# A change to a kernel

A Trainium2 kernel in raw Bass for eight cores. Each change is traced through the code before it is run; then its result is given, and at the end why.

## The inputs

From the reference program:

~~~python
kernel_name = 'mk_recurrent_d2_jaxref_r8_a1a90c'
~~~

The reference program's inputs, by name, type and shape, before any split over the cores:

~~~text
L0_attn_x: float32 [4, 1024, 128]
L0_attn_g1: float32 [128]
L0_attn_b1: float32 [128]
L0_attn_Wqkv_a: float32 [128, 384]
L0_attn_bqkv_a: float32 [384]
L0_attn_Wp_a: float32 [128, 128]
L0_attn_bp_a: float32 [128]
L0_attn_Wqkv_s: float32 [128, 384]
L0_attn_bqkv_s: float32 [384]
L0_attn_Wo_s: float32 [128, 128]
L0_attn_bo_s: float32 [128]
L0_attn_Wo: float32 [128, 128]
L0_attn_bo: float32 [128]
L0_attn_gm: float32 [128]
L0_attn_bm: float32 [128]
L0_attn_W1: float32 [128, 512]
L0_attn_b1m: float32 [512]
L0_attn_W2: float32 [512, 128]
L0_attn_b2m: float32 [128]
L0_ffn_W_fc: float32 [512, 128]
L0_ffn_ln_w: float32 [512]
L0_ffn_ln_b: float32 [512]
L0_ffn_W_proj: float32 [128, 512]
L1_attn_wq: float32 [1024, 128]
L1_attn_wk: float32 [1024, 128]
L1_attn_wv: float32 [1024, 128]
L1_attn_wo: float32 [128, 1024]
L1_ffn_w_gate: float32 [352, 128]
L1_ffn_w_up: float32 [352, 128]
L1_ffn_w_down: float32 [128, 352]
~~~

## The kernel

This version passes the check below. Parts that the changes do not touch are left out, as marked.

~~~python
from contextlib import ExitStack
import numpy as np
import concourse.bass as bass
from concourse import mybir
F32 = mybir.dt.float32
F32R = mybir.dt.float32r
BF16 = mybir.dt.bfloat16
I32 = mybir.dt.int32
ALU = mybir.AluOpType
ACT = mybir.ActivationFunctionType
X = mybir.AxisListType.X
NB, L, C = 1, 1024, 128
NCORES, NSEQ = 8, 4
P = 128
T = L // P
H0, E0 = 16, 8
# ... lines 17 to 19 left out
FF, FB = 512, 4
FI = 352
QB = 16
WIN_SCALE = float(np.float32(1) / np.sqrt(np.float32(E0)))
L1_SCALE = float(E1) ** -0.5
NEG = -1e30
LN_EPS = 1e-5
# ... lines 27 to 29 left out
W_QKVA, W_QKVS, W_PA, W_OS, W_O, W_1, W_2, W_FC, W_PROJ = 0, 384, 768, 896, 1024, 1152, 1664, 2176, 2688
W_N = 3200
V_G1, V_B1, V_BQA, V_BKA, V_BQS, V_BKS, V_BPA, V_BOS, V_GM, V_BM, V_B1M, V_LNW, V_LNB = (
    0, 1, 2, 3, 4, 5, 6, 7, 8, 9, 10, 14, 18)
V_N = 22
R_BV, R_BO, R_B2 = 0, 256, 384
R_N = 512
JOBS = (
    [("xaT", "a", 0), ("ka", "v", 1), ("qa", "v", 2), ("ks", "a", 3)]
    + [(f"KT{t}", "av"[t % 2], t) for t in range(4)]
# ... lines 40 to 55 stand in the diff
    def __call__(self, b, count):
        return self.sem, b * self.per_seq + (self.before + count)
TQ = T // 2
# ... lines 59 to 64 left out
NPAIR = H1 // 2
# ... lines 66 to 93 left out
VPAD = 24 + 32 * H0
RING = ring_order()
RING_AT = {use: at for at, use in enumerate(RING)}
RING_BANKS = (4, 5, 7)
T_ORDER = ((0, 1, 2, 4, 3), (1, 2, 0, 4, 3))
# ... lines 99 to 104 stand in the diff
            return ctx.enter_context(nc.sbuf_tensor(name, shape, dt))
        def sem(name):
            return ctx.enter_context(nc.semaphore(name))
        def sig(name, per_seq, before=0):
            return Signal(sem(name), per_seq, before)
        cst = sb("cst", [P, C_N])
        vec = sb("vec", [P, V_N])
        row = sb("row", [P, R_N])
        ident = cst[:, C_ID:C_ID + P]
# ... lines 114 to 118 left out
        sel = [cst[:, C_SELA:C_SELA + P], cst[:, C_SELB:C_SELB + P]]
        neg = sb("neg", [P, P])
        mhalf = sb("mhalf", [P, T])
# ... lines 122 to 125 left out
        bsum = sb("bsum", [P, 1])
# ... lines 127 to 130 left out
        xs = sb("xs", [P, T, C])
        xn = sb("xn", [P, T, C])
        xa = sb("xa", [P, T, C])
        tmp = sb("tmp", [P, T, C])
        st = sb("st", [P, 8, T])
        hst = sb("hst", [P, 5, T])
        xnT = sb("xnT", [P, L])
        xaT = sb("xaT", [P, L])
        wdT = xaT[:, TQ * P:TQ * P + 3 * P].rearrange("p (k n) -> p k n", k=3)
        sumT = sb("sumT", [P, L])
        x1 = sb("x1", [P, T, C])
        s0 = sb("s0", [P, T, C])
        gate = sb("gate", [P, T, C])
        xc = sumT[:, :].rearrange("p (t c) -> p t c", t=T)
# ... lines 145 to 174 left out
        with ExitStack() as layer0:
# ... lines 176 to 190 left out
            rdenT, qf, kf, z0, z1, z2, z3, zfree, ktok_, state_ = (work[:, k * L:(k + 1) * L] for k in range(10))
            ktok, state = (w.rearrange("p (t c) -> p t c", t=T) for w in (ktok_, state_))
            val = sb0("val", [P, T, 2 * C])
            winT = sb0("winT", [P, L])
            linT = sb0("linT", [P, L])
# ... lines 196 to 198 left out
            lin_rd = z3[:, :].rearrange("p (t h e) -> p t h e", t=T, e=E0)
            own_p = own_p + [linT[:, 0:GH * P].rearrange("p (j r) -> p j r", j=GH)]
        if True:
# ... lines 202 to 206 left out
            wqkT = sb1("wqkT", [P, 2, NPAIR, P])
# ... lines 208 to 220 left out
        oT = [hw_flat[:, k * 512:(k + 1) * 512] for k in range(2)] \
            + [w.rearrange("p t c -> p (t c)") for w in (xs[:, 0:TQ, :], xs[:, TQ:T, :])]
        rdT, xqT = (hw_flat[:, k * 512:(k + 1) * 512] for k in range(2, 4))
        xnq = xa[:, TQ:T, :]
        xdq = xa[:, 0:TQ, :]
        x1q = s0[:, 0:TQ, :]
        pair = [ctx.enter_context(nc.psum_tensor(f"pair{i}", [P, 2, 512], F32)) for i in range(4)]
        def flat(k):
# ... lines 229 to 240 stand in the diff
        row_in = sem("row_in")
        wts_in = sem("wts_in")
# ... lines 243 to 249 left out
        pool_const = sem("pool_const")
        filled = sig("filled", len(JOBS))
# ... lines 252 to 260 stand in the diff
        den_in = sig("denominator_products", 1)
        state_step = sig("state_step", T - 1)
# ... lines 263 to 273 left out
        kv_out = sig("kv_products", 2)
# ... lines 275 to 294 left out
        den_rec = sig("denominators_inverted", 1)
        den_wide = sig("denominators_spread", 1)
        rdl_full = sig("lin_rden_transposed", 2)
        rdl_out = sig("lin_rdenT_ready", 2)
# ... lines 299 to 306 stand in the diff
        g_full = sem("g_filled")
        g_ready = sem("g_ready")
# ... lines 309 to 335 left out
        fp4_abs = sem("fp4_abs_sign")
# ... lines 337 to 344 left out
        def drained(eng, b, name):
            k = JOB[name]
            eng.wait_ge(*(by_v if JOBS[k][1] == "v" else by_a)(b, drained_count(k)))
# ... lines 348 to 385 left out
        def _(sp):
            sp.dma_start(xs[:, :, :], x.rearrange("(t p) c -> p t c", p=P)).then_inc(x_in.sem, 16)
            sp.dma_start(wts[:, W_PA:W_N], wtab[:, W_PA:W_N]).then_inc(wts_in, 16)
# ... lines 389 to 394 left out
            drained(sp, 0, "QT3")
            sp.dma_start(hw[:, :, :, :], head_w).then_inc(hw_in, 16)
            sp.wait_ge(xb_ready.sem, 1)
            drained(sp, 0, "xnT")
# ... lines 399 to 401 left out
            sp.dma_start(xn[:, 6:8, :].rearrange("p t c -> p (t c)"), w_down[:, 0:2 * P]).then_inc(wstage_in, 16)
# ... lines 403 to 407 left out
        def _(pool):
            pool.memset(mhalf[:, :], -0.5).then_inc(pool_const, 1)
# ... lines 410 to 414 left out
            pool.wait_ge(pool_const, 5)
# ... lines 416 to 421 stand in the diff
            pool.tensor_scalar(wq, wq, WIN_SCALE, 0.0, ALU.mult, ALU.add).then_inc(wq_scaled, 1)
            rstd(0, 1, st[:, 5, :], st[:, 4, :])
            pool.wait_ge(set_v, 8)
            for k, w in enumerate((W_FC, W_PROJ)):
                m = wts[:, w:w + FF]
                above, below = ((linT, sumT)[k][:, n * FF:(n + 1) * FF] for n in range(2))
# ... lines 428 to 431 left out
            for b in range(NB):
                pool.wait_ge(row_in, 16)
                drained(pool, b, "xaT")
                pool.tensor_tensor(xa[:, :, :], xn[:, :, :], row[:, R_BO:R_BO + C].unsqueeze(1)
                                   .broadcast_to([P, T, C]), ALU.add).then_inc(xb_ready.sem, 1)
# ... lines 437 to 444 left out
                def pad_values(n):
                    if n == 0:
                        drained(pool, b, "v1")
# ... lines 448 to 454 left out
                def win_mask(u):
# ... lines 456 to 459 left out
                        pool.wait_ge(*win_pv(b, (u - 6) // 4 + 1))
# ... lines 461 to 470 stand in the diff
                def lin_values(n):
                    if n < 5:
                        pool.wait_ge(*win_pv(b, T - 1 if n < 2 else T))
                    else:
                        pool.wait_ge(*lin_pv(b, n - 4))
                    pool.tensor_copy(pad_heads(lin_pad[n % 5]), val[:, n, C:2 * C].rearrange("p (h e) -> p h e", e=E0))\
                        .then_inc(lin_padded.sem, 1)
                def lin_mask(n):
                    pool.wait_ge(*lin_raw(b, n + 1))
                    to = am[(4 * n + 3) % 8]
# ... lines 481 to 511 stand in the diff
                    fown[0] += 1
                    ins.then_inc(f_own, 1)
                    pool.wait_ge(f_own, fown[0])
                def own_blocks(dst, src):
                    flink(pool.tensor_scalar(tmp[:, 0:TQ, :], src[:, 0::2, :], pick[0], None, ALU.mult))
                    flink(pool.tensor_scalar(tmp[:, TQ:T, :], src[:, 1::2, :], pick[1], None, ALU.mult))
# ... lines 518 to 520 left out
                def fp4_step(part, n):
# ... lines 522 to 524 left out
                    b3 = lambda ap: ap.rearrange("p (n q) -> p n q", q=QB)
                    scale = lambda k: qsc[:, k, part * nb:part * nb + size // QB].unsqueeze(2)\
                        .broadcast_to([P, size // QB, QB])
                    if n == 0:
                        pool.wait_ge(fp4_abs, 2 * (part + 1))
# ... lines 530 to 535 left out
                    elif n < FP4_STEPS - 1:
# ... lines 537 to 543 left out
                        elif op == "step":
                            flink(pool.tensor_tensor(fy_, fy_, fz1[:, 0:size], ALU.add))
                        else:
                            flink(pool.tensor_scalar((fz0 if n == 3 else fz1)[:, 0:size], fa_, op, None, ALU.is_gt))
                    else:
                        dst = wdq if part == 0 else (
# ... lines 550 to 560 stand in the diff
                own_blocks(x1q, x1).then_inc(x1q_ready, 1)
# ... lines 562 to 565 left out
        def _(act):
            act.dma_start(vec[:, :], vtab).then_inc(vec_in, 16)
            act.dma_start(cst[:, :], ctab).then_inc(cst_in, 16)
            act.dma_start(wts[:, 0:W_PA], wtab[:, 0:W_PA]).then_inc(qkv_in, 16)
# ... lines 570 to 572 left out
            for dst, src, n in ((ident_b, C_ID, P), (causal_b, C_CAUS, 2 * P)):
                act.activation(dst[:, :], cst[:, src:src + n], ACT.Copy).then_inc(set_a, 1)
# ... lines 575 to 577 left out
            for k, reps_of in enumerate(((0, 1), (2, 3), (0, 2), (1, 3))):
                to = pick_rep[:, k, :, :].rearrange("p t (g r e) -> p t g r e", r=4, e=E0)
                for rep in reps_of:
                    act.activation(to[:, :, :, rep, :], id4, ACT.Copy).then_inc(reps, 1)
            for k, w in enumerate((W_FC, W_PROJ)):
                act.activation(gate[:, 4 * k:4 * k + 4, :].rearrange("p t c -> p (t c)"), wts[:, w:w + FF], ACT.Abs,
                               accum_out=rsum[:, k:k + 1]).then_inc(abs_sums, 1)
            act.wait_ge(set_v, 5)
            for b in range(NB):
                def full(name):
                    act.wait_ge(*filled(b, JOB[name] + 1))
                full("xaT")
                act.activation(xaT[:, :], jflat("xaT"), ACT.Identity, bias=vec[:, V_B1:V_B1 + 1],
                               scale=vec[:, V_G1:V_G1 + 1]).then_inc(by_a.sem, 1)
                def features(job, neg_part, pos_part, bias, minus_bias, scale):
# ... lines 593 to 595 left out
                    act.activation(pos_part[:, :], jflat(job), ACT.Relu, bias=bias, scale=scale).then_inc(by_a.sem, 1)
# ... lines 597 to 617 left out
                def win_exps(u):
# ... lines 619 to 622 left out
                    for j in range(GH):
                        h = GH * (u % 4) + j
                        ins = act.activation(pr[u % 3][:, j, :], S[:, j, P:2 * P], ACT.Exp,
                                             bias=nmx[:, u % 4, j:j + 1], accum_out=den[:, u // 4 % 2, h:h + 1])
                    ins.then_inc(win_exp.sem, 1)
                def win_rdenT(n):
# ... lines 629 to 631 left out
                    act.activation(rdT_w[:, :], bank(6)[:, 0:P], ACT.Copy).then_inc(win_rdT.sem, 1)
# ... lines 633 to 653 left out
                def lin_copy(n):
# ... lines 655 to 657 left out
                    elif n == 0:
# ... lines 659 to 704 stand in the diff
                    act.wait_ge(k_full, k_count(i, a))
                    act.activation(kT_hi[i % 2][:, a * 512:(a + 1) * 512], ring_bank("k", i, a), ACT.Copy)\
                       .then_inc(k_hi, 1)
                def q_hi_part(i):
                    act.wait_ge(q_full, i + 1)
                    act.activation(qT_hi[i % 2][:, :], ring_bank("q", i), ACT.Copy, scale=L1_SCALE).then_inc(q_hi, 1)
                def exp(i, n, h):
                    j = SLOTS[n]
                    act.wait_ge(s_max, (i * TQ + n) * 2 + h + 1)
                    act.activation(pb[2 * (i % 2) + h][:, P_AT[j]:P_AT[j] + WIDTH[j]], scores_of(j, h), ACT.Exp,
                                   bias=nm1[:, i % 2, h, j:j + 1], accum_out=dn1[:, i % 2, h, j:j + 1]).then_inc(s_exp, 1)
                def pt_part(p, g):
# ... lines 717 to 720 left out
                    act.activation(pt[n % NPT][0], ring_bank("t", p, g, 0), ACT.Copy).then_inc(t_a, 1)
# ... lines 722 to 725 left out
                def rdenT_part(p):
# ... lines 727 to 729 left out
                    act.activation(rdT, ring_bank("rd", p), ACT.Copy).then_inc(rT_ready, 1)
                def fp4_parts(part):
                    act.wait_ge(fp4_done, part)
                    if part == 1:
                        src, size = xnq.rearrange("p t n -> p (t n)"), TQ * C
                        act.wait_ge(xnq_ready, 1)
                    else:
                        src, size = hh[:, (part - 2) * 2:(part - 1) * 2, :].rearrange("p t n -> p (t n)"), HALF
                        act.wait_ge(x_by_v, 2 * (part - 1))
                    act.activation(fa[:, 0:size], src, ACT.Abs).then_inc(fp4_abs, 1)
# ... lines 740 to 814 left out
        def _(dve):
            own = [0]
            def bc(ap, n):
                return ap.unsqueeze(2).broadcast_to([P, ap.shape[1], n])
# ... lines 819 to 837 left out
            def center(link, b, k, src):
                for step in range(5):
                    center_step(link, src, step)
                dve.wait_ge(*rstd_out(b, k + 1))
# ... lines 842 to 880 left out
            for b in range(NB):
                own[0] = 0
                def link(ins):
                    own[0] += 1
                    ins.then_inc(v_own, 1)
                    dve.wait_ge(v_own, setup_steps + own[0])
                def full(name):
                    dve.wait_ge(*filled(b, JOB[name] + 1))
# ... lines 889 to 907 left out
                dve.tensor_copy(xnT[:, :], jflat("xnT")).then_inc(by_v.sem, 1)
# ... lines 909 to 947 left out
                for n in range(T + 1):
# ... lines 949 to 960 left out
                    if n == 6:
                        dve.wait_ge(*den_full(b, 1))
                        dve.tensor_scalar(z1[:, 0:P], bank(6)[:, 0:P], 1e-6, None, ALU.add).then_inc(den_out.sem, 1)
# ... lines 964 to 972 left out
                    if n == 6:
                        dve.wait_ge(*den_out(b, 1))
                        dve.reciprocal(z1[:, P:2 * P], z1[:, 0:P]).then_inc(den_rec.sem, 1)
# ... lines 976 to 983 left out
                def lin_norm(n):
# ... lines 985 to 988 left out
                    dve.tensor_tensor(linT[:, at], bank(6 + n % 2)[:, 0:P], rdenT[:, at], ALU.mult).then_inc(lin_out.sem, 1)
                for n in range(T + 1):
# ... lines 991 to 994 left out
                        lin_norm(n - 1)
# ... lines 996 to 1031 stand in the diff
                    dve.tensor_tensor(kT_lo[i % 2][:, at], ring_bank("k", i, a), kT_hi[i % 2][:, at], ALU.subtract)\
                       .then_inc(k_lo, 1)
# ... lines 1034 to 1037 left out
                def row_max(i, n, h):
                    j = SLOTS[n]
                    dve.wait_ge(s_full, (i * TQ + n) * 2 + h + 1)
                    dve.tensor_reduce(nm1[:, i % 2, h, j:j + 1], scores_of(j, h), X, ALU.max, negate=True).then_inc(s_max, 1)
                def row_rden(p):
# ... lines 1043 to 1046 left out
                    dve.tensor_copy(rd_wide, rd1[:, :, :].rearrange("p h j -> p j h").unsqueeze(3)
                                    .broadcast_to([P, TQ, 2, E1])).then_inc(r_ready, 1)
# ... lines 1049 to 1054 left out
                def out_part(p):
# ... lines 1056 to 1059 left out
                    dve.tensor_tensor(oT[p % 4], bank(6), rdT, ALU.mult).then_inc(o_ready, 1)
# ... lines 1061 to 1132 left out
                last = ring_bank("out", 1).rearrange("p (t c) -> p t c", t=TQ)
                link(dve.tensor_tensor(tmp[:, 0:TQ, :], last, gate[:, 0:TQ, :], ALU.mult))
                dve.tensor_tensor(xdq, tmp[:, 0:TQ, :], resid, ALU.add).then_inc(ready, 1)
        @block.tensor
        def _(pe):
            def mm(o, lhsT, rhs, start=True, stop=True, **kw):
                return pe.matmul(o, lhsT, rhs, start=start, stop=stop, **kw)
            pe.wait_ge(cst_in, 16)
            pe.wait_ge(pool_const, 5)
            pe.wait_ge(abs_sums, 2)
# ... lines 1143 to 1150 stand in the diff
                def transpose_tiles(name, src):
                    begin(name)
                    for t in range(T):
                        ins = pe.transpose(jtiles(name)[:, t, :], src[:, t, :], ident)
                    end(ins)
                def wide(name, lhsT, rhs):
                    begin(name)
                    for a in range(2):
                        ins = mm(jflat(name)[:, a * 512:(a + 1) * 512], lhsT, rhs[:, a * 512:(a + 1) * 512])
                    end(ins)
                pe.wait_ge(*xn_ready(b, 2))
                transpose_tiles("xaT", xa)
                drained(pe, b, "xaT")
# ... lines 1164 to 1177 left out
                drained(pe, b, "ka")
# ... lines 1179 to 1181 left out
                drained(pe, b, "qa")
                for t in range(4):
                    replicate(f"QT{t}", t, 0, qa_hi, qa_lo)
                transpose_tiles("xnT", xn)
# ... lines 1186 to 1299 left out
                def lin_values(n):
                    o = bank(6 + n % 2)
                    if n == 0:
                        pe.wait_ge(*rdl_out(b, 2))
                    elif n == 1:
                        pe.wait_ge(*win_out(b, T))
                    else:
                        pe.wait_ge(*lin_out(b, n - 1))
                    if n == 1:
                        pe.wait_ge(*state_step(b, T - 1))
                    if n:
                        mm(o[:, 0:P], state[:, n, :], qf[:, n * P:(n + 1) * P], stop=False, skip_group_check=True)
                    pe.wait_ge(*lin_padded(b, n + 1))
                    pe.wait_ge(*lin_am(b, 3 * n + 3))
                    pe.wait_ge(*lin_own(b, n + 1))
                    for j in range(GH):
                        for g in range(4):
                            ins = mm(o[32 * g:32 * g + 32, 0:P], pad_window(lin_pad[n % 5], GH * g + j),
                                     am[(4 * n + g) % 8][:, j, :], start=(n == 0 and j == 0), stop=(j == GH - 1),
                                     skip_group_check=True)
                    ins.then_inc(lin_pv.sem, 1)
                def hidden(t):
                    if t >= 2:
                        pe.wait_ge(*fc_gelu(b, t - 1))
                    elif t == 0:
# ... lines 1325 to 1330 stand in the diff
                    for t in range(2 * n, min(2 * n + 2, T)):
# ... lines 1332 to 1391 stand in the diff
                    return ring_bank(*use)
                def proj_k(i, a):
                    mm(take("k", i, a), wqkT[:, 1, i, :], xnT[:, a * 512:(a + 1) * 512]).then_inc(k_full, 1)
                def proj_q(i):
                    mm(take("q", i), wqkT[:, 0, i, :], xqT).then_inc(q_full, 1)
                def scores(i, *slots):
# ... lines 1398 to 1470 left out
                def ffn(name):
# ... lines 1472 to 1490 left out
                    elif name[0] in "gu":
# ... lines 1492 to 1494 left out
                        ins = mm(o[:, 0:FI], xaT[:, t * P:(t + 1) * P], wgT[:, "gu".index(name[0]), :])
                    else:
                        k = int(name[3])
                        n = min(P, FI - k * P)
                        pe.wait_ge(fp4_done, 4)
# ... lines 1500 to 1512 stand in the diff
                for i in range(NPAIR + 2):
# ... lines 1514 to 1590 left out
        tri, full = (f > p) * np.float32(NEG), np.full((P, P), np.float32(NEG))
# ... lines 1592 to 1612 left out
~~~

## The check

Each version is built for the chip and then run in the instruction-level simulator with its race detector on. The run must end, and the outputs must be finite and agree with the reference within bounds. A version can fail by a data race, a semaphore race, a deadlock, NaN or inf, wrong values, a read of memory that it has not written, or a refusal by the build. The simulator fills memory that was never written with NaN and refuses most reads of bytes that still belong to an earlier tile. The race detector takes semaphore waits and drains, with what follows from them, as order. Queue order serves between TensorE's matmuls and transposes, except in the row-tile case below; on another engine it does not order a compute instruction's write after an earlier compute instruction's read, whatever the distance. It also counts as data races, when nothing orders them, two engines on one PSUM bank and 32-partition quadrant, reads included; two matmuls from different row tiles of one tiling mode into one bank and quadrant; and two Pool instructions in which different Q7 cores both read or both write the same 16 partitions, the cores being counted from each operand's start partition. A wait on an engine's compute instruction covers its earlier compute instructions. Most reads of SBUF or PSUM bytes last written under another tensor's name are refused, padding included.

## Change 1, to the kernel above

~~~diff
--- before.py
+++ after.py
@@ -40,16 +40,23 @@
     + [("qs", "a", 0)]
     + [(f"QT{t}", "av"[t % 2], (t + 1) % 4) for t in range(4)]
     + [("xnT", "v", 1), ("v0", "v", 3), ("v1", "v", 2),
-     ("sumT", "a", 0), ("fT_0", "a", 1), ("mixed", "v", 2), ("fT_1", "a", 3), ("fT_2", "a", 0), ("fT_3", "a", 1),
-     ("ffn", "a", 3), ("hT", "a", 2)]
-    + [(f"w1_{f}", "a", (0, 1, 3, 2)[f]) for f in range(FB)] + [("mlp", "v", 0)]
-    + [("x1T", "v", 2)]
+     ("sumT0", "a", "b4"), ("mixed0", "v", "b0"), ("sumT1", "a", "b5")]
+    + [("fT_00", "a", "b1"), ("fT_10", "a", "b2"), ("mixed1", "v", "b3"), ("fT_20", "a", "b6"), ("fT_30", "a", "b7")]
+    + [(f"fT_{f}1", "a", ("b1", "b2", "b6", "b7")[f]) for f in range(FB)]
+    + [("ffn0", "a", "b4"), ("ffn1", "a", "b5"), ("hT0", "a", "b0"), ("hT1", "a", "b3")]
+    + [(f"w1_{f}0", "a", ("b1", "b2", "b6", "b7")[f]) for f in range(FB)]
+    + [(f"w1_{f}1", "a", ("b4", "b5", "b1", "b2")[f]) for f in range(FB)]
+    + [("mlp0", "v", "b0"), ("mlp1", "v", "b3"), ("x1T0", "a", "b0"), ("x1T1", "a", "b3")]
 )
 JOB = {name: k for k, (name, _, _) in enumerate(JOBS)}
 def drained_count(k):
     return sum(1 for _, e, _ in JOBS[:k + 1] if e == JOBS[k][1])
-def before_on_pair(k):
-    return max((i for i in range(k) if JOBS[i][2] == JOBS[k][2]), default=None)
+def banks_of(k):
+    where = JOBS[k][2]
+    return (int(where[1]),) if isinstance(where, str) else (2 * where, 2 * where + 1)
+def before_on_banks(k):
+    last = {max((i for i in range(k) if n in banks_of(i)), default=None) for n in banks_of(k)}
+    return sorted(last - {None})
 class Signal:
     def __init__(self, sem, per_seq, before=0):
         self.sem, self.per_seq, self.before = sem, per_seq, before
@@ -99,6 +106,7 @@
 HALF = TQ // 2 * FI
 WN = 2 * 3 * P + FI
 FP4_STEPS = 18
+FP4_BEFORE = 7
 def program(nc, x, head_w, wv_t, wo_t, wtab, vtab, rtab, ctab, w_gate, w_up, w_down, out):
     with ExitStack() as ctx:
         def sb(name, shape, dt=F32):
@@ -229,12 +237,13 @@
             return pair[k][:, :, :].rearrange("p a n -> p (a n)")
         def tiles(k):
             return flat(k).rearrange("p (t n) -> p t n", n=P)
-        def jflat(name):
-            return flat(JOBS[JOB[name]][2])
-        def jtiles(name):
-            return tiles(JOBS[JOB[name]][2])
         def bank(n):
             return pair[n // 2][:, n % 2, :]
+        def jflat(name):
+            where = JOBS[JOB[name]][2]
+            return bank(int(where[1])) if isinstance(where, str) else flat(where)
+        def jtiles(name):
+            return jflat(name).rearrange("p (t n) -> p t n", n=P)
         vec_in = sem("vec_in")
         cst_in = sem("cst_in")
         qkv_in = sem("qkv_in")
@@ -252,9 +261,11 @@
         by_v = sig("drained_by_vector", sum(e == "v" for _, e, _ in JOBS))
         by_a = sig("drained_by_scalar", sum(e == "a" for _, e, _ in JOBS))
         v_own = sem("v_own")
-        stat_in = sig("stat_in", 5)
-        rstd_out = sig("rstd_out", 5)
-        xn_ready = sig("xn_ready", 5)
+        stat_in = sig("stat_in", 7)
+        rstd_out = sig("rstd_out", 7)
+        xn_ready = sig("xn_ready", 6)
+        ln_mean = sig("ln_mean", 4)
+        ln_sq = sig("ln_squares", 4)
         feat_neg = sig("feat_neg", 2)
         feat_exp = sig("feat_exp", 2)
         feat = sig("features", 2)
@@ -299,8 +310,9 @@
         lin_out = sig("lin_out", T)
         fc_full = sig("fc_filled", T)
         fc_gelu = sig("fc_gelu", T)
-        hid_mean = sig("hid_mean", 1)
+        hid_mean = sig("hid_mean", 4)
         hid_sq = sig("hid_squares", 1)
+        hid_shift = sig("hid_shift", 1)
         hid_norm = sig("hid_norm", T)
         xq_full = sem("xq_filled")
         xq_ready = sem("xq_ready")
@@ -416,6 +428,10 @@
             def rstd(b, k, dst, src):
                 pool.wait_ge(*stat_in(b, k + 1))
                 pool.tensor_tensor(dst, src, mhalf[:, :], ALU.pow).then_inc(rstd_out.sem, 1)
+            def rstd_half(k, a):
+                at = slice(4 * a, 4 * a + 4)
+                pool.wait_ge(*stat_in(0, k + 1))
+                pool.tensor_tensor(st[:, 3, at], st[:, 2, at], mhalf[:, 0:4], ALU.pow).then_inc(rstd_out.sem, 1)
             rstd(0, 0, st[:, 3, :], st[:, 2, :])
             pool.wait_ge(qkv_in, 16)
             wq = wts[:, W_QKVA:W_QKVA + C]
@@ -461,10 +477,11 @@
                     pool.tensor_tensor(own_p[u % 6], whole[u % 6],
                                        cst[:, C_KLE:C_KLE + P].unsqueeze(1).broadcast_to([P, GH, P]), ALU.mult)\
                         .then_inc(win_own.sem, 1)
-                def state_sums():
-                    pool.wait_ge(*kv_out(b, 2))
-                    pool.tensor_copy(state[:, 1, :], tmp[:, 0, :]).then_inc(state_step.sem, 1)
-                    for n in range(2, T):
+                def state_sum(n):
+                    if n == 1:
+                        pool.wait_ge(*kv_out(b, 2))
+                        pool.tensor_copy(state[:, 1, :], tmp[:, 0, :]).then_inc(state_step.sem, 1)
+                    else:
                         pool.wait_ge(*state_step(b, n - 1))
                         pool.tensor_tensor(state[:, n, :], state[:, n - 1, :], tmp[:, n - 1, :], ALU.add)\
                             .then_inc(state_step.sem, 1)
@@ -481,31 +498,35 @@
                     pool.tensor_tensor(to, to, cst[:, C_KLE:C_KLE + P].unsqueeze(1).broadcast_to([P, GH, P]), ALU.mult)\
                         .then_inc(lin_own.sem, 1)
                 for n in range(T + 1):
-                    if n == T - 1:
-                        pool.wait_ge(*den_rec(b, 1))
-                        pool.tensor_copy(lin_rd, z1[:, P:2 * P].rearrange("p (t h) -> p t h", h=H0).unsqueeze(3)
-                                         .broadcast_to([P, T, H0, E0])).then_inc(den_wide.sem, 1)
                     if n < T:
                         pad_values(n)
                     for u in range(4 * n - 3, 4 * n + 1):
                         if 0 <= u < 4 * T:
                             win_mask(u)
+                        if u == 4 * (T - 1) - 3:
+                            pool.wait_ge(*den_rec(b, 1))
+                            pool.tensor_copy(lin_rd, z1[:, P:2 * P].rearrange("p (t h) -> p t h", h=H0).unsqueeze(3)
+                                             .broadcast_to([P, T, H0, E0])).then_inc(den_wide.sem, 1)
                     if 2 <= n < T:
                         mask_queries(n - 2)
                     if n == 5:
                         pool.wait_ge(*scan_out(b, 1))
                         pool.tensor_tensor(z2[:, :], z0[:, :], qf[:, :], ALU.mult).then_inc(den_in.sem, 1)
-                    if n == 6:
-                        state_sums()
                 for n in range(5):
                     lin_values(n)
+                state_sum(1)
                 for n in range(T):
                     lin_mask(n)
+                    if n + 2 < T:
+                        state_sum(n + 2)
                     if n < 2:
                         mask_queries(n + 6)
                     if n + 5 < T:
                         lin_values(n + 5)
-                rstd(b, 2, hst[:, 4, :], hst[:, 3, :])
+                    if n == 5:
+                        rstd(b, 2, hst[:, 4, :], hst[:, 3, :])
+                for a in range(2):
+                    rstd_half(3 + a, a)
                 pick = [cst[:, C_PICK + k:C_PICK + k + 1] for k in range(2)]
                 fown = [0]
                 def flink(ins):
@@ -550,11 +571,10 @@
                             xdq if part == 1 else hh[:, (part - 2) * 2:(part - 1) * 2, :]).rearrange("p t n -> p (t n)")
                         pool.tensor_tensor(dst, fy_, fs_, ALU.mult).then_inc(fp4_done, 1)
                 for n in range(FP4_STEPS):
-                    if n == 3:
-                        rstd(b, 3, st[:, 3, :], st[:, 2, :])
-                    if n == 10:
-                        rstd(b, 4, st[:, 3, :], st[:, 2, :])
-                        pool.wait_ge(*xn_ready(b, 4))
+                    if n == FP4_BEFORE:
+                        for a in range(2):
+                            rstd_half(5 + a, a)
+                        pool.wait_ge(*xn_ready(b, 6))
                         own_blocks(xnq, xn).then_inc(xnq_ready, 1)
                         pool.wait_ge(xnq_ready, 1)
                     fp4_step(0, n)
@@ -659,46 +679,84 @@
                         act.wait_ge(*win_pv(b, T))
                     act.activation(am[(4 * n + 3) % 8].rearrange("p j r -> p (j r)"), bank(3), ACT.Copy)\
                        .then_inc(lin_raw.sem, 1)
+                def hidden_squares(t):
+                    ins = act.activation(h_sq[t], hid[:, t, :], ACT.Square, bias=hst[:, 1, t:t + 1],
+                                         accum_out=hst[:, 2, t:t + 1])
+                    if t == T - 1:
+                        ins.then_inc(hid_sq.sem, 1)
+                def hidden_norm(t):
+                    act.activation(hid[:, t, :], hid[:, t, :], ACT.Identity, bias=hst[:, 0, t:t + 1],
+                                   scale=hst[:, 4, t:t + 1]).then_inc(hid_norm.sem, 1)
+                def drain_sumT(a):
+                    full(f"sumT{a}")
+                    act.activation(sumT[:, a * 512:(a + 1) * 512], jflat(f"sumT{a}"), ACT.Identity, bias=bsum[:, 0:1])\
+                       .then_inc(by_a.sem, 1)
                 for n in range(T):
                     lin_copy(n)
                     for t in range(2 * n, min(2 * n + 2, T)):
                         act.wait_ge(*fc_full(b, t + 1))
                         act.activation(hid[:, t, :], bank(4 + t % 2), ACT.Gelu, accum_out=hst[:, 0, t:t + 1])\
                            .then_inc(fc_gelu.sem, 1)
-                    if n == 5:
-                        act.wait_ge(*hid_mean(b, 1))
-                    if n >= 5:
-                        for t in range(3 * (n - 5), min(3 * (n - 4), T)):
-                            ins = act.activation(h_sq[t], hid[:, t, :], ACT.Square, bias=hst[:, 1, t:t + 1],
-                                                 accum_out=hst[:, 2, t:t + 1])
-                ins.then_inc(hid_sq.sem, 1)
-                def drain_fT(f):
-                    full(f"fT_{f}")
-                    act.activation(hidT[:, f, :], jflat(f"fT_{f}"), ACT.Identity,
+                    if 1 <= n < 5:
+                        act.wait_ge(*hid_mean(b, n))
+                        for t in range(2 * n - 2, 2 * n):
+                            hidden_squares(t)
+                    if n == 6:
+                        act.wait_ge(*hid_shift(b, 1))
+                        drain_sumT(0)
+                    if n >= 6:
+                        for t in range(4 * (n - 6), 4 * (n - 5)):
+                            hidden_norm(t)
+                def drain_fT(f, a):
+                    full(f"fT_{f}{a}")
+                    act.activation(hidT[:, f, a * 512:(a + 1) * 512], jflat(f"fT_{f}{a}"), ACT.Identity,
                                    bias=vec[:, V_LNB + f:V_LNB + f + 1],
                                    scale=vec[:, V_LNW + f:V_LNW + f + 1]).then_inc(by_a.sem, 1)
-                full("sumT")
-                act.activation(sumT[:, :], jflat("sumT"), ACT.Identity, bias=bsum[:, 0:1]).then_inc(by_a.sem, 1)
+                def ln_squares(k, src):
+                    act.wait_ge(*ln_mean(b, k + 1))
+                    for t in range(4 * (k % 2), 4 * (k % 2) + 4):
+                        ins = act.activation(tmp[:, t, :], src[:, t, :], ACT.Square, bias=st[:, 1, t:t + 1],
+                                             accum_out=st[:, 6, t:t + 1])
+                    ins.then_inc(ln_sq.sem, 1)
+                drain_sumT(1)
+                ln_squares(0, s0)
+                for f in range(FB):
+                    drain_fT(f, 0)
+                ln_squares(1, s0)
+                for f in range(FB):
+                    drain_fT(f, 1)
                 act.wait_ge(wstage_in, 16 * 6)
                 for dst, func in ((fa, ACT.Abs), (fs, ACT.Sign)):
                     for src, at in wstage:
                         ins = act.activation(dst[:, at], src, func)
                     ins.then_inc(fp4_abs, 1)
-                for f in range(FB):
-                    drain_fT(f)
-                full("ffn")
-                act.activation(gate[:, :, :], jtiles("ffn"), ACT.Silu).then_inc(by_a.sem, 1)
-                full("hT")
-                act.activation(xaT[:, :], jflat("hT"), ACT.Identity, bias=vec[:, V_BM:V_BM + 1],
-                               scale=vec[:, V_GM:V_GM + 1]).then_inc(by_a.sem, 1)
-                for f in range(FB):
-                    full(f"w1_{f}")
-                    act.activation(h1T[:, f, :], jflat(f"w1_{f}"), ACT.Gelu,
-                                   bias=vec[:, V_B1M + f:V_B1M + f + 1]).then_inc(by_a.sem, 1)
-                for n, at in enumerate((2, 3, 6, 7)):
+                for a in range(2):
+                    full(f"ffn{a}")
+                    act.activation(gate[:, 4 * a:4 * a + 4, :], jtiles(f"ffn{a}"), ACT.Silu).then_inc(by_a.sem, 1)
+                for a in range(2):
+                    full(f"hT{a}")
+                    act.activation(xaT[:, a * 512:(a + 1) * 512], jflat(f"hT{a}"), ACT.Identity,
+                                   bias=vec[:, V_BM:V_BM + 1], scale=vec[:, V_GM:V_GM + 1]).then_inc(by_a.sem, 1)
+                for a in range(2):
+                    for f in range(FB):
+                        full(f"w1_{f}{a}")
+                        act.activation(h1T[:, f, a * 512:(a + 1) * 512], jflat(f"w1_{f}{a}"), ACT.Gelu,
+                                       bias=vec[:, V_B1M + f:V_B1M + f + 1]).then_inc(by_a.sem, 1)
+                def weights_part(n):
                     act.wait_ge(g_full, n + 1)
-                    act.activation(wqkT[:, n // 2, 4 * (n % 2):4 * (n % 2) + 4, :].rearrange("p h c -> p (h c)"), bank(at),
-                                   ACT.Copy).then_inc(g_ready, 1)
+                    act.activation(wqkT[:, n // 2, 4 * (n % 2):4 * (n % 2) + 4, :].rearrange("p h c -> p (h c)"),
+                                   bank((1, 2, 6, 7)[n]), ACT.Copy).then_inc(g_ready, 1)
+                def drain_x1T(a):
+                    full(f"x1T{a}")
+                    act.activation(xnT[:, a * 512:(a + 1) * 512], jflat(f"x1T{a}"), ACT.Copy).then_inc(by_a.sem, 1)
+                ln_squares(2, x1)
+                weights_part(0)
+                weights_part(1)
+                ln_squares(3, x1)
+                weights_part(2)
+                weights_part(3)
+                drain_x1T(0)
+                drain_x1T(1)
                 act.wait_ge(xq_full, 1)
                 act.activation(xqT, bank(6), ACT.Copy).then_inc(xq_ready, 1)
                 def k_hi_part(i, a):
@@ -996,36 +1054,71 @@
                     if n == 2:
                         dve.wait_ge(wstage_in, 16 * 6)
                         fp4_scales(link, 0, xn[:, :, :], wdn_rest[:, :].unsqueeze(1))
+                    if 1 <= n < 5:
+                        at = slice(2 * n - 2, 2 * n)
+                        dve.wait_ge(*fc_gelu(b, 2 * n))
+                        dve.tensor_scalar(hst[:, 1, at], hst[:, 0, at], -1.0 / FF, None, ALU.mult)\
+                           .then_inc(hid_mean.sem, 1)
                     if n == 5:
-                        dve.wait_ge(*fc_gelu(b, T))
-                        dve.tensor_scalar(hst[:, 1, :], hst[:, 0, :], -1.0 / FF, None, ALU.mult)\
-                           .then_inc(hid_mean.sem, 1)
-                dve.wait_ge(*hid_sq(b, 1))
-                dve.tensor_scalar(hst[:, 3, :], hst[:, 2, :], 1.0 / FF, LN_EPS, ALU.mult, ALU.add)\
-                   .then_inc(stat_in.sem, 1)
-                dve.wait_ge(*rstd_out(b, 3))
-                for t in range(T):
-                    dve.tensor_scalar(hid[:, t, :], hid[:, t, :], hst[:, 1, t:t + 1], hst[:, 4, t:t + 1],
-                                      ALU.add, ALU.mult).then_inc(hid_norm.sem, 1)
-                full("mixed")
+                        dve.wait_ge(*hid_sq(b, 1))
+                        dve.tensor_scalar(hst[:, 3, :], hst[:, 2, :], 1.0 / FF, LN_EPS, ALU.mult, ALU.add)\
+                           .then_inc(stat_in.sem, 1)
+                    if n == 6:
+                        dve.wait_ge(*rstd_out(b, 3))
+                        dve.tensor_tensor(hst[:, 0, :], hst[:, 1, :], hst[:, 4, :], ALU.mult).then_inc(hid_shift.sem, 1)
+                def half_of(a):
+                    return slice(4 * a, 4 * a + 4)
+                def ln_mean_part(src, a):
+                    at = half_of(a)
+                    link(dve.tensor_reduce(st[:, 0, at], src[:, at, :], X, ALU.add))
+                    dve.tensor_scalar(st[:, 1, at], st[:, 0, at], -1.0 / C, None, ALU.mult).then_inc(ln_mean.sem, 1)
+                def ln_var_part(k, a):
+                    at = half_of(a)
+                    dve.wait_ge(*ln_sq(b, k + 1))
+                    dve.tensor_scalar(st[:, 2, at], st[:, 6, at], 1.0 / C, LN_EPS, ALU.mult, ALU.add)\
+                       .then_inc(stat_in.sem, 1)
+                def ln_norm_part(k, dst, src, a):
+                    dve.wait_ge(*rstd_out(b, 4 + k))
+                    for t in range(4 * a, 4 * a + 4):
+                        ins = dve.tensor_scalar(dst[:, t, :], src[:, t, :], st[:, 1, t:t + 1], st[:, 3, t:t + 1],
+                                                ALU.add, ALU.mult)
+                    ins.then_inc(xn_ready.sem, 1)
+                def mixed_part(a):
+                    at = half_of(a)
+                    full(f"mixed{a}")
+                    dve.tensor_tensor(s0[:, at, :], jtiles(f"mixed{a}"), xa[:, at, :], ALU.add).then_inc(by_v.sem, 1)
+                    drained(dve, b, f"mixed{a}")
+                    ln_mean_part(s0, a)
+                def gated_part(a):
+                    at = half_of(a)
+                    drained(dve, b, f"ffn{a}")
+                    link(dve.tensor_tensor(tmp[:, at, :], s0[:, at, :], gate[:, at, :], ALU.mult))
+                    link(dve.tensor_tensor(s0[:, at, :], tmp[:, at, :], xs[:, at, :], ALU.add))
+                def mlp_part(a):
+                    at = half_of(a)
+                    full(f"mlp{a}")
+                    dve.tensor_tensor(tmp[:, at, :], jtiles(f"mlp{a}"), gate[:, at, :], ALU.mult).then_inc(by_v.sem, 1)
+                    drained(dve, b, f"mlp{a}")
+                    link(dve.tensor_tensor(x1[:, at, :], tmp[:, at, :], s0[:, at, :], ALU.add))
+                    ln_mean_part(x1, a)
                 dve.wait_ge(*xb_ready(b, 1))
-                dve.tensor_tensor(s0[:, :, :], jtiles("mixed"), xa[:, :, :], ALU.add).then_inc(by_v.sem, 1)
-                drained(dve, b, "mixed")
-                center(link, b, 3, s0[:, :, :])
-                dve.tensor_tensor(xa[:, :, :], xc[:, :, :], bc(st[:, 3, :], C), ALU.mult).then_inc(xn_ready.sem, 1)
+                mixed_part(0)
+                mixed_part(1)
+                ln_var_part(0, 0)
+                ln_var_part(1, 1)
+                ln_norm_part(0, xa, s0, 0)
+                ln_norm_part(1, xa, s0, 1)
+                dve.wait_ge(*xn_ready(b, 4))
                 link(dve.tensor_tensor(s0[:, :, :], s0[:, :, :], bcm(row[:, R_B2:R_B2 + C], T), ALU.add))
-                drained(dve, b, "ffn")
-                link(dve.tensor_tensor(tmp[:, :, :], s0[:, :, :], gate[:, :, :], ALU.mult))
-                link(dve.tensor_tensor(s0[:, :, :], tmp[:, :, :], xs[:, :, :], ALU.add))
-                full("mlp")
-                dve.tensor_tensor(tmp[:, :, :], jtiles("mlp"), gate[:, :, :], ALU.mult).then_inc(by_v.sem, 1)
-                drained(dve, b, "mlp")
-                link(dve.tensor_tensor(x1[:, :, :], tmp[:, :, :], s0[:, :, :], ALU.add))
-                center(link, b, 4, x1[:, :, :])
-                dve.tensor_tensor(xn[:, :, :], xc[:, :, :], bc(st[:, 3, :], C), ALU.mult).then_inc(xn_ready.sem, 1)
-                dve.wait_ge(*xn_ready(b, 4))
-                full("x1T")
-                dve.tensor_copy(xnT[:, :], jflat("x1T")).then_inc(by_v.sem, 1)
+                gated_part(0)
+                gated_part(1)
+                dve.wait_ge(fp4_abs, 2)
+                mlp_part(0)
+                ln_var_part(2, 0)
+                mlp_part(1)
+                ln_norm_part(2, xn, x1, 0)
+                ln_var_part(3, 1)
+                ln_norm_part(3, xn, x1, 1)
                 def k_lo_part(i, a):
                     dve.wait_ge(k_hi, k_count(i, a))
                     at = slice(a * 512, (a + 1) * 512)
@@ -1143,8 +1236,7 @@
             mm(bank(7)[:, 0:2], ones[:, :], rsum[:, :]).then_inc(set_pe, 1)
             for b in range(NB):
                 def begin(name):
-                    k = before_on_pair(JOB[name])
-                    if k is not None:
+                    for k in before_on_banks(JOB[name]):
                         drained(pe, b, JOBS[k][0])
                 def end(ins):
                     ins.then_inc(filled.sem, 1)
@@ -1325,6 +1417,12 @@
                         pe.wait_ge(tern_ready, 2)
                         drained(pe, b, "xnT")
                     mm(bank(4 + t % 2), xnT[:, t * P:(t + 1) * P], wfc).then_inc(fc_full.sem, 1)
+                def projected(a):
+                    begin(f"sumT{a}")
+                    pe.wait_ge(*lin_out(b, 4 * a + 4))
+                    at = slice(a * 512, (a + 1) * 512)
+                    mm(jflat(f"sumT{a}"), wts[:, W_PA:W_PA + C], winT[:, at], stop=False)
+                    end(mm(jflat(f"sumT{a}"), wts[:, W_OS:W_OS + C], linT[:, at], start=False))
                 for n in range(T + 1):
                     if n < T:
                         lin_products(n)
@@ -1332,60 +1430,75 @@
                         hidden(t)
                     if n:
                         lin_values(n - 1)
-                pe.wait_ge(*lin_out(b, T))
-                begin("sumT")
+                    if n == 6:
+                        pe.wait_ge(*fc_gelu(b, T))
+                        projected(0)
+                def mixed(a):
+                    begin(f"mixed{a}")
+                    drained(pe, b, f"sumT{a}")
+                    for t in range(4 * a, 4 * a + 4):
+                        ins = mm(jtiles(f"mixed{a}")[:, t % 4, :], sumT[:, t * P:(t + 1) * P], wts[:, W_O:W_O + C])
+                    end(ins)
+                def transpose_hidden(f, a):
+                    begin(f"fT_{f}{a}")
+                    pe.wait_ge(*hid_norm(b, 4 * a + 4))
+                    for t in range(4 * a, 4 * a + 4):
+                        ins = pe.transpose(jtiles(f"fT_{f}{a}")[:, t % 4, :], hid[:, t, f * P:(f + 1) * P], ident)
+                    end(ins)
+                def hidden_out(a):
+                    begin(f"ffn{a}")
+                    drained(pe, b, f"fT_3{a}")
+                    for t in range(4 * a, 4 * a + 4):
+                        for f in range(FB):
+                            ins = mm(jtiles(f"ffn{a}")[:, t % 4, :], hidT[:, f, t * P:(t + 1) * P], wproj[:, f, :],
+                                     start=(f == 0), stop=(f == FB - 1))
+                    end(ins)
+                def transpose_half(name, a, src, normed):
+                    begin(f"{name}{a}")
+                    pe.wait_ge(*xn_ready(b, normed))
+                    for t in range(4 * a, 4 * a + 4):
+                        ins = pe.transpose(jtiles(f"{name}{a}")[:, t % 4, :], src[:, t, :], ident)
+                    end(ins)
+                def mlp_in(f, a):
+                    begin(f"w1_{f}{a}")
+                    drained(pe, b, f"hT{a}")
+                    end(mm(jflat(f"w1_{f}{a}"), wts[:, W_1 + f * P:W_1 + (f + 1) * P], xaT[:, a * 512:(a + 1) * 512]))
+                def mlp_out(a):
+                    begin(f"mlp{a}")
+                    drained(pe, b, f"w1_3{a}")
+                    for t in range(4 * a, 4 * a + 4):
+                        for f in range(FB):
+                            ins = mm(jtiles(f"mlp{a}")[:, t % 4, :], h1T[:, f, t * P:(t + 1) * P],
+                                     wts[:, W_2 + f * P:W_2 + (f + 1) * P], start=(f == 0), stop=(f == FB - 1))
+                    end(ins)
+                mixed(0)
+                projected(1)
+                transpose_hidden(0, 0)
+                transpose_hidden(1, 0)
+                mixed(1)
+                transpose_hidden(2, 0)
+                transpose_hidden(3, 0)
+                for f in range(FB):
+                    transpose_hidden(f, 1)
+                hidden_out(0)
+                hidden_out(1)
+                transpose_half("hT", 0, xa, 3)
+                transpose_half("hT", 1, xa, 4)
                 for a in range(2):
-                    at = slice(a * 512, (a + 1) * 512)
-                    o = jflat("sumT")[:, at]
-                    mm(o, wts[:, W_PA:W_PA + C], winT[:, at], stop=False)
-                    ins = mm(o, wts[:, W_OS:W_OS + C], linT[:, at], start=False)
-                end(ins)
-                def transpose_hidden(f):
-                    begin(f"fT_{f}")
-                    for t in range(T):
-                        ins = pe.transpose(jtiles(f"fT_{f}")[:, t, :], hid[:, t, f * P:(f + 1) * P], ident)
-                    end(ins)
-                pe.wait_ge(*hid_norm(b, T))
-                transpose_hidden(0)
-                begin("mixed")
-                drained(pe, b, "sumT")
-                for t in range(T):
-                    ins = mm(jtiles("mixed")[:, t, :], sumT[:, t * P:(t + 1) * P], wts[:, W_O:W_O + C])
-                end(ins)
-                for f in range(1, FB):
-                    transpose_hidden(f)
-                begin("ffn")
-                drained(pe, b, "fT_3")
-                for t in range(T):
                     for f in range(FB):
-                        ins = mm(jtiles("ffn")[:, t, :], hidT[:, f, t * P:(t + 1) * P], wproj[:, f, :],
-                                 start=(f == 0), stop=(f == FB - 1))
-                end(ins)
-                pe.wait_ge(*xn_ready(b, 3))
-                transpose_tiles("hT", xa)
-                drained(pe, b, "hT")
-                for f in range(FB):
-                    wide(f"w1_{f}", wts[:, W_1 + f * P:W_1 + (f + 1) * P], xaT)
-                begin("mlp")
-                drained(pe, b, "w1_3")
-                for t in range(T):
-                    for f in range(FB):
-                        ins = mm(jtiles("mlp")[:, t, :], h1T[:, f, t * P:(t + 1) * P],
-                                 wts[:, W_2 + f * P:W_2 + (f + 1) * P], start=(f == 0), stop=(f == FB - 1))
-                end(ins)
+                        mlp_in(f, a)
+                mlp_out(0)
+                mlp_out(1)
                 pe.wait_ge(hw_in, 16 * 4)
-                for n, at in enumerate((2, 3, 6, 7)):
+                for n, at in enumerate((1, 2, 6, 7)):
                     for k in range(4):
                         at_p = 4 * (n % 2) + k
                         ins = pe.transpose(bank(at)[:, k * P:(k + 1) * P], hw[:, at_p, n // 2, :], ident)
                     ins.then_inc(g_full, 1)
-                pe.wait_ge(*xn_ready(b, 4))
-                pe.wait_ge(g_ready, 4)
-                transpose_tiles("x1T", xn)
                 def take(*use):
                     at = RING_AT[use]
                     if at < 3:
-                        drained(pe, b, "x1T")
+                        drained(pe, b, f"x1T{min(at, 1)}")
                         pe.wait_ge(g_ready, 4)
                     else:
                         pe.wait_ge(*ring_released(RING[at - 3]))
@@ -1500,13 +1613,18 @@
                         for t in range(TQ):
                             ins = pe.transpose(o[0:n, t * P:(t + 1) * P], hh[:, t, k * P:k * P + n], ident)
                     ins.then_inc(x_full, 1)
-                drained(pe, b, "x1T")
+                def select_queries(*slots):
+                    for j in slots:
+                        for k in range(2):
+                            ins = mm(bank(6)[:, j * P:(j + 1) * P], xn[:, 2 * j + k, :], sel[k], start=(k == 0), stop=(k == 1))
+                    return ins
+                transpose_half("x1T", 0, xn, 5)
+                pe.wait_ge(g_ready, 4)
+                select_queries(0, 1)
                 proj_k(0, 0)
+                transpose_half("x1T", 1, xn, 6)
+                select_queries(2, 3).then_inc(xq_full, 1)
                 proj_k(0, 1)
-                for j in range(TQ):
-                    for k in range(2):
-                        ins = mm(bank(6)[:, j * P:(j + 1) * P], xn[:, 2 * j + k, :], sel[k], start=(k == 0), stop=(k == 1))
-                ins.then_inc(xq_full, 1)
                 pe.wait_ge(xq_ready, 1)
                 proj_q(0)
                 pe.wait_ge(set_a, 2)
~~~

### Trace

1. The hunks in order.
   - Job table: late jobs become half jobs on single banks (`"b4"`, `"b0"` and so on); `banks_of` and `before_on_banks` replace the pair lookup.
   - `FP4_BEFORE = 7`; `jflat`/`jtiles` resolve single banks.
   - Signals: `stat_in` and `rstd_out` go to 7 per sequence, `xn_ready` to 6, `hid_mean` to 4; `ln_mean`, `ln_sq` and `hid_shift` are new.
   - Pool: adds `rstd_half`; `state_sums()` becomes `state_sum(n)`, moved from the window loop into the linear loop; the `lin_rd` write moves to just after `win_mask(25)`; `rstd(b, 2, ...)` moves to linear trip 5.
   - Pool fp4 loop: two half rstds at step 7, then `xn_ready` 6.
   - ACT: squares on trips 1 to 4; `drain_sumT(0)` and in-place `hidden_norm` on trips 6 and 7; half drains, `ln_squares`, weight copies, x1T drains.
   - DVE: per-trip `hid_mean`, `hid_shift`, half layer norms.
   - PE: `begin` loops over banks; `projected(0)` at trip 6; half jobs; `take` and the x1T/xq order.

2. Job order against the `filled` counter. PE issues sumT0, mixed0, sumT1, fT_00, fT_10, mixed1, fT_20, fT_30, the four fT_f1, ffn0, ffn1, hT0, hT1, w1_f0, w1_f1, mlp0, mlp1, x1T0, x1T1. The table has the same sequence. ACT drains sumT0, sumT1, fT_f0, fT_f1, ffn, hT, w1, x1T, again in table order; DVE drains mixed0, mixed1, mlp0, mlp1. The counts agree.

3. Does `projected(0)` overwrite bank 4 while hidden units still use it? `bank(4 + t % 2)` serves t = 0..7, issued on PE trips 0 to 3. At trip 6, `pe.wait_ge(*fc_gelu(b, T))` requires all eight Gelu reads to be done. Its `linT` half has `lin_out(b, 4)`, and `winT` has `win_out(b, T)`, waited for in `lin_values(1)`. Closed for the bank and the operands.

4. Is the in-place `hidden_norm` ordered after the squares that read `hid` on the same queue? ACT squares reach `hid_sq`; DVE waits on that and raises `stat_in` 3; Pool's rstd raises `rstd_out` 3; DVE waits for it and raises `hid_shift`, for which ACT waits before any norm. The chain also covers `hst[:, 4, :]` and the rewrite of `hst[:, 0, :]`. PE transposes wait for `hid_norm(b, 4 * a + 4)`. Closed.

5. Now the moved state sums. Producer on Pool: `state_sum(1)` comes after the five initial `lin_values`, then the loop runs `lin_mask(n)` followed by `if n + 2 < T: state_sum(n + 2)`. Each sum increments `state_step` by 1. With T = 8:
   - before the loop: state 1, count 1;
   - trip 0, after `lin_mask(0)`: state 2, count 2;
   - trip 2, after `lin_mask(2)`: state 4, count 4;
   - trip 3, after `lin_mask(3)`: state 5, count 5;
   - trip 5, after `lin_mask(5)`: state 7, count 7.
   The total matches the signal's T - 1 = 7.

6. Who consumes that count? PE's `lin_values(n)` has `if n == 1: pe.wait_ge(*state_step(b, T - 1))`, so it waits for 7. Is that line altered by the diff? It lies between the hunks starting at old line 1143 and old line 1325. The first ends with an offset of +92, since 1143,8 becomes 1236,7, and the second begins 1325 to 1417, again +92. No hunk lies between them, so the wait for 7 stays. Before the change all seven sums came in the window loop's n == 6 trip, ahead of every `lin_mask`.

7. Can the count reach 7 while PE stands at that wait? PE's loop does `lin_products(n)`, then hidden units, then `lin_values(n - 1)`. `lin_values(1)` therefore runs on trip 2, after `lin_products(0)`, `(1)` and `(2)` only. `lin_products(3)` lies behind the wait on the same queue.
   - ACT's `lin_copy(n)` copies `bank(3)`, where the last linear product for n lands, and raises `lin_raw`. Its own entry wait is among lines left out, but the copy reads what PE produces for n, so `lin_copy(3)` must follow `lin_products(3)`. With PE stopped, `lin_raw` stays at 3.
   - Pool's `lin_mask(3)` begins `pool.wait_ge(*lin_raw(b, n + 1))`, that is, 4. Pool has by then done `lin_mask(2)` and `state_sum(4)`, so `state_step` is 4.
   - PE needs 7.
   The cycle is PE at `state_step` 7, Pool at `lin_raw` 4, ACT at the product for n = 3, which is PE.

8. Could another instruction raise `state_step` to break the cycle? The printed increments are the two in `state_sum`, and Pool runs its stream in program order, so sums 5 to 7 cannot pass `lin_mask(3)`. Could `lin_raw` run ahead without PE? That would need ACT to copy a bank for n = 3 before its product exists; a copy without that wait would have been an unordered read in the passing version. A PE stall earlier in the trip would only stop things sooner. The cycle does not depend on timing.

9. Do the DVE additions ease it? On trip 3 DVE needs products of that trip for its part of `am`, and `fc_gelu` 6 for `hid_mean` 3, which need hidden units of PE trip 2. Neither raises `state_step`.

10. Remaining places.
   - The later `lin_rd` write follows `win_mask(25)`, whose printed wait is `win_pv` (25 - 6) // 4 + 1 = 5; the PE consumer of `den_wide` is among lines left out.
   - Banks 0 to 3 for mixed and fT follow `lin_values(7)`, which waits for `lin_am` 24 and `lin_own` 8.
   - Banks 6 and 7 for fT_20 and fT_30 follow `projected(1)`'s `lin_out` 8.
   - The placement of `h_sq` is among lines left out; squares now begin on trip 1, so an alias cannot be excluded. At most it would be a possible race.
   - The x1T halves: ring slots 0, 1 and 2 wait on x1T0, x1T1 and x1T1, plus `g_ready` 4.

11. Weighing. The earlier halves and bank moves trace as ordered where their lines are printed. The delayed state sums meet an unchanged wait for all seven on PE trip 2, while sums 5 to 7 stand behind masks needing PE trips 3 to 5. That is a certain circular wait on every schedule, ahead of any late-phase question. The forecast is a hang in the linear attention loop, with PE waiting at `state_step` 7 and the count standing at 4.

Verdict before the run: it deadlocks (chance of passing: 3 in 100).

### Result

The version deadlocked.

~~~text
DeadlockException: Deadlock detected!
simulate(): machine quiescent with 32 timeline(s) still parked — deadlock:
  core 0 I-1605: parked on SemWait { wait: SyncWait { sync_type: semaphore, id: 156, ant_name: Some("lin_pv"), wait_mode: sem_ge_imm, wait_value: Some(2), wait_reg: None }, receive_overhead_ns: 7 }
  core 0 I-251: parked on SemWait { wait: SyncWait { sync_type: semaphore, id: 156, ant_name: Some("lin_pv"), wait_mode: sem_ge_imm, wait_value: Some(2), wait_reg: None }, receive_overhead_ns: 35 }
[cut]
~~~

## Trying a fix

Steps 6 and 7 found it: PE's `lin_values(1)` waits for `state_step` 7. The cut message shows two waits for `lin_pv` 2; Pool's `lin_values(6)` makes that wait on trip 1, so the count stops at 3, not 4. Each product needs only sums up to its own n.

~~~diff
--- before.py
+++ after.py
@@ -1398,7 +1398,6 @@
                     else:
                         pe.wait_ge(*lin_out(b, n - 1))
-                    if n == 1:
-                        pe.wait_ge(*state_step(b, T - 1))
                     if n:
+                        pe.wait_ge(*state_step(b, n))
                         mm(o[:, 0:P], state[:, n, :], qf[:, n * P:(n + 1) * P], stop=False, skip_group_check=True)
                     pe.wait_ge(*lin_padded(b, n + 1))
~~~

`state_sum(n)` follows `lin_mask(n - 2)` and at most the Pool wait for `lin_pv` n - 2, both behind PE work already done when `lin_values(n)` waits for count n. The last product still waits for 7, so later writers of `tmp` remain ordered behind the sums through PE. The main risk is a second fault hidden by the hang: the earlier squares into `h_sq`, whose placement is left out, or the late half jobs. Chance of passing: 77 in 100.

The patched version passed the check.

The run confirms that waiting for `state_step(b, n)` ends the hang, and shows no second fault in the late half jobs or the earlier squares into `h_sq`; the patched version was not run on a chip. The patch cures the fault: each product still waits for the state it reads. It gives up no part of the change. Pool's `lin_values(n + 5)` calls need no mending, since their waits can now be met.

## Why change 1 failed

A wait can be met only if no increment that it counts stands behind the waiter's own later work. The rule comes from the code's queue order. Before the change, all seven sums preceded Pool's linear loop, so the wait for the full count was safe. A chip would hang too: the Trainium skill, on debugging hangs, lists unsatisfiable semaphore waits as a cause.

The trace in hindsight. Steps 5 to 7 decided it: six of the seven sums in the loop against an unchanged wait for seven.

Step 7 is false in "Pool has by then done `lin_mask(2)` and `state_sum(4)`, so `state_step` is 4": Pool parks on trip 1 in `lin_values(6)`, with `state_step` at 3. Its cycle with Pool at `lin_raw` 4 is false for the same reason. Its third member, "ACT at the product for n = 3", is false too: the cycle is PE and Pool alone. Step 11 repeats "the count standing at 4"; it is 3. Both steps passed over the printed `lin_values(n + 5)` call and its wait for `lin_pv`.

Step 7's account of `lin_copy` rested on left-out lines, though the cycle does not need it. The `h_sq` and `den_wide` doubts of step 10 are answered by the patched version, which keeps those lines and passes.

To carry over. When a producer's work is spread over a loop, recheck each consumer that waits for the full count, and walk the producer's own queue in order, every wait included, to find where it first stops.
